# A change to a kernel

A Trainium2 kernel in raw Bass. Each change is traced through the code before it is run; then its result is given, and at the end why.

## The inputs

From the reference program:

~~~python
kernel_name = 'mk_xattn_ffn_d1_seqx_r8_1ece05'
~~~

The reference program's inputs, by name, type and shape:

~~~text
x: float32 [16, 256, 128]
ctx_768: float32 [16, 64, 96]
L0_xattn_Wq: float32 [128, 128]
L0_xattn_bq: float32 [128]
L0_xattn_Wk: float32 [96, 128]
L0_xattn_bk: float32 [128]
L0_xattn_Wv: float32 [96, 128]
L0_xattn_bv: float32 [128]
L0_xattn_Wo: float32 [128, 128]
L0_xattn_bo: float32 [128]
L0_ffn_gate_w: float32 [64, 128]
L0_ffn_gate_bias: float32 [64]
L0_ffn_eg_w: float32 [64, 64, 128]
L0_ffn_eu_w: float32 [64, 64, 128]
L0_ffn_ed_w: float32 [64, 128, 64]
L0_ffn_sg_w: float32 [128, 128]
L0_ffn_su_w: float32 [128, 128]
L0_ffn_sd_w: float32 [128, 128]
~~~

## The kernel

This version passes the check below. Parts that the changes do not touch are left out, as marked.

~~~python
from contextlib import ExitStack
import numpy as np
import concourse.bass as bass
from concourse import mybir
F32 = mybir.dt.float32
BF16 = mybir.dt.bfloat16
I32 = mybir.dt.int32
U32 = mybir.dt.uint32
ALU = mybir.AluOpType
ACT = mybir.ActivationFunctionType
AX = mybir.AxisListType
P = 128
B = 16
TPB = 2
TOK = TPB * P
KV = 64
D = 128
DC = 96
NH = 16
DH = D // NH
HP = NH // 2
VW = 2 * (DH + 1)
E = 64
INTER = 64
G = 8
TG = 4
TOPK = 6
QUAD = 4
SLOTS = 4
PAGES = E + B * TOK * TOPK // P
NQ = PAGES // QUAD
CODE, EXPERT, WEIGHT = D, D + 1, D + 2
PC = D + 3
FILL = B * TOK * TOPK // P // B
FIRST_FILL = PAGES % FILL
FILLS_AHEAD = 1 + (E - FIRST_FILL) // FILL + 1
NO_CODE = 1000000
SCALE = 1.0 / float(np.sqrt(DH))
EPS = 1e-5
BIG = 3.0e38
TAKEN = -1.0e38
ROUTE_STEPS = 20
PLACE_STEPS = 21
NCONST = 9
MADE = 12
def build(nc, x, ctx_rows, wq, bq, wk, bk, wv, bv, wo, bo, gate_w, gate_bias, eg, eu, ed, sg, su, sd, out, pages, results):
    with ExitStack() as ctx:
        def sb(name, shape, dt=F32):
            return ctx.enter_context(nc.sbuf_tensor(name, shape, dt))
        def ps(name, cols):
            return ctx.enter_context(nc.psum_tensor(name, [P, cols], F32))
        def sem(name):
            return ctx.enter_context(nc.semaphore(name))
        bank_s = [ps(f"bank_s{j}", 1024) for j in range(TPB)]
        bank_q = ps("bank_q", 512)
        bank_o = ps("bank_o", 512)
# ... lines 57 to 66 left out
        xb = sb("xb", [P, B * TPB, D])
        ident = sb("ident", [P, P])
        before = sb("before", [P, P])
# ... lines 70 to 97 left out
        st2 = sb("st2", [P, TPB, 6])
        mv2 = sb("mv2", [P, TPB, 2])
        ve2 = sb("ve2", [P, TPB])
        rstd2 = sb("rstd2", [P, TPB])
# ... lines 102 to 113 left out
        o_t = sb("o_t", [P, TOK])
        xn2 = sb("xn2", [P, TPB, D])
# ... lines 116 to 126 left out
        weight = sb("weight", [P, TPB, TOPK])
# ... lines 128 to 135 left out
        jump = sb("jump", [P, E])
        jumped = sb("jumped", [P, E])
# ... lines 138 to 142 left out
        place_i = [sb(f"place_i{t}", [P, TOPK], I32) for t in range(TPB)]
        payload = [sb(f"payload{t}", [P, TOPK, PC]) for t in range(TPB)]
        pg = [sb(f"pg{j}", [P, QUAD, PC]) for j in range(SLOTS)]
        codes = [sb(f"codes{j}", [P, QUAD], I32) for j in range(SLOTS)]
# ... lines 147 to 159 left out
        w_flat = w_gu[:, :, :].rearrange("p e i -> p (e i)")
        ys = [w_flat[:, j * 2 * TOPK * D:(j + 1) * 2 * TOPK * D].rearrange("p (t k h) -> p t k h", t=2, k=TOPK)
              for j in range(SLOTS)]
        x_first, x_rest, const_in, gate_in = sem("x_first"), sem("x_rest"), sem("const_in"), sem("gate_in")
# ... lines 164 to 168 left out
        st1_done, mv1_done, ve1_done, rstd1_done = sem("st1_done"), sem("mv1_done"), sem("ve1_done"), sem("rstd1_done")
        st2_done, mv2_done, ve2_done, rstd2_done = sem("st2_done"), sem("mv2_done"), sem("ve2_done"), sem("rstd2_done")
        xn_ready, xb_ready, xt_done, xts_ready = sem("xn_ready"), sem("xb_ready"), sem("xt_done"), sem("xts_ready")
        qkv_done, k_ready, q_ready = sem("qkv_done"), sem("k_ready"), sem("q_ready")
        kexp_ready, vblk_ready = sem("kexp_ready"), sem("vblk_ready")
        scores_done, mx_done, shifted, p_ready = sem("scores_done"), sem("mx_done"), sem("shifted"), sem("p_ready")
        pt_done, pt_ready, pv_done = sem("pt_done"), sem("pt_ready"), sem("pv_done")
        rsum_done, o_ready, ot_done, ot_ready = sem("rsum_done"), sem("o_ready"), sem("ot_done"), sem("ot_ready")
        wo_done, x2_done = sem("wo_done"), sem("x2_done")
        xn2_ready, x2t_done, x2t_ready = sem("xn2_ready"), sem("x2t_done"), sem("x2t_ready")
        logit_done, sig_ready, route, chosen_ready = sem("logit_done"), sem("sig_ready"), sem("route"), sem("chosen_ready")
        ranks_done, ranks_ready, placed = sem("ranks_done"), sem("ranks_ready"), sem("placed")
        payload_x, place_ready, code_ready, spared, digits_done, packed = sem("payload_x"), sem("place_ready"), sem("code_ready"), sem("spared"), sem("digits_done"), sem("packed")
        scattered = [sem(f"scattered{t}") for t in range(TPB)]
        wgu_done, wgu_ready, wd_done, wd_ready = sem("wgu_done"), sem("wgu_ready"), sem("wd_done"), sem("wd_ready")
# ... lines 184 to 187 left out
        sh_gate, sh_silu, sh_up, sh_ready, sh_done, sh_added = (sem("sh_gate"), sem("sh_silu"), sem("sh_up"), sem("sh_ready"),
                                                                sem("sh_done"), sem("sh_added"))
        ys_in = [sem(f"ys_in{j}") for j in range(SLOTS)]
        empty_zeroed, added, summed, out_done = sem("empty_zeroed"), sem("added"), sem("summed"), sem("out_done")
        x_v = x.rearrange("b (t p) h -> p (b t) h", p=P)
        out_v = out.rearrange("b (t p) h -> p (b t) h", p=P)
        eg_v = eg.rearrange("(w j a) i h -> w (a i) j h", j=2, a=2)
        eu_v = eu.rearrange("(w j a) i h -> w (a i) j h", j=2, a=2)
        ed_v = ed.rearrange("(w e) h i -> w h e i", e=4)
        fill_v = pages[FIRST_FILL * P:PAGES * P, :].rearrange("(k p r) c -> k p (r c)", p=P, r=FILL)
        quad_v = pages.rearrange("(q g p) c -> q p g c", g=QUAD, p=P)
        ys_v = results.rearrange("(t p k) h -> p t k h", p=P, k=TOPK)
        def line(ap):
            return ap.rearrange("(a n) -> a n", a=1)
        def col(ap):
            return ap.rearrange("(p a) -> p a", a=1)
        def stages(b):
            if not isinstance(b, int):
                return True, True, True, True, True
            return b + 2 < B, b + 1 < B, 0 <= b < B, 1 <= b <= B, 2 <= b
        def phase1(body):
            for b in range(-1, 3):
                body(b)
            return range(3, B - 3), range(B - 3, B + 2)
        block = ctx.enter_context(nc.Block())
        @block.sync
        def _(sp):
            def load_ctx(b):
                for half in range(2):
                    sp.dma_start(ctx_s[half * KV:(half + 1) * KV, :], ctx_rows[bass.ds(b, 1), :, :].rearrange(
                        "a s d -> (a s) d")).then_inc(ctx_in, 16)
            def load_raw(w):
                sp.dma_start(raw_w[:, 0:2, :], eg_v[bass.ds(w, 1), :, :, :].rearrange(
                    "a p j h -> (a p) j h")).then_inc(raw_in, 16)
                sp.dma_start(raw_w[:, 2:4, :], eu_v[bass.ds(w, 1), :, :, :].rearrange(
                    "a p j h -> (a p) j h")).then_inc(raw_in, 16)
                sp.dma_start(raw_w[:, 4:6, :].rearrange("p j (e i) -> p (j e) i", e=2), ed_v[
                    bass.ds(w, 1), :, :, :].rearrange("a h e i -> (a h) e i")).then_inc(raw_in, 16)
            def prefill(k):
                sp.wait_ge(prefilled, 16 * (k + 1))
                sp.dma_start(fill_v[bass.ds(k, 1), :, :].rearrange("k p c -> (k p) c"),
                             empty[:, :, :].rearrange("p r c -> p (r c)")).then_inc(prefilled, 16)
            def load_batch(b):
                sp.wait_ge(xt_done, b + 1)
                load_ctx(b + 1)
                sp.wait_ge(wd_done, b + 1)
                load_raw(b)
# ... lines 235 to 257 left out
            for t in range(TPB):
                sp.wait_ge(scattered[t], 16 * TOPK * B)
            def load_quads(i, first):
                for j in range(SLOTS):
                    q = i * SLOTS + j
                    if not first:
                        sp.wait_ge(code_ready, q - SLOTS + 1)
                    sp.dma_start(pg[j][:, :, :], quad_v[bass.ds(q, 1), :, :, :].rearrange(
                        "a p g c -> (a p) g c")).then_inc(page_in[j], 16)
            load_quads(0, True)
            with sp.Fori(1, NQ // SLOTS) as i:
                load_quads(i, False)
# ... lines 270 to 272 left out
            def load_results(i, first):
                for j in range(SLOTS):
                    n = i * SLOTS + j
                    if not first:
                        sp.wait_ge(summed, n - SLOTS + 1)
                    sp.dma_start(ys[j], ys_v[:, bass.ds(n * 2, 2), :, :]).then_inc(ys_in[j], 16)
            load_results(0, True)
            with sp.Fori(1, B // SLOTS) as i:
                load_results(i, False)
            sp.wait_ge(out_done, 16 * B)
        @block.gpsimd
        def _(pool):
# ... lines 285 to 302 left out
            pool.iota(iota_e[:, :], [[1, E]], base=0, channel_multiplier=0,
                      allow_small_or_imprecise_dtypes=True).then_inc(made, 1)
            pool.iota(base2[:, :], [[P, E]], base=2 * P, channel_multiplier=0,
                      allow_small_or_imprecise_dtypes=True).then_inc(made, 1)
            for t in range(TPB):
                pool.iota(payload[t][:, :, CODE].bitcast(I32), [[1, TOPK]], base=t * P * TOPK - TOK * TOPK,
                          channel_multiplier=TOPK).then_inc(made, 1)
            pool.memset(v_all[:, :, :, :], 0.0).then_inc(values_zeroed, 1)
            def rstd(n, mv_done, ve_done, rstd_done, mv, ve, r):
                pool.wait_ge(mv_done, TPB * (n + 1))
                pool.tensor_tensor(ve[:, :], mv[:, :, 1], eps_s[:, :], ALU.add).then_inc(ve_done, 1)
                pool.wait_ge(ve_done, n + 1)
                pool.tensor_tensor(r[:, :], ve[:, :], minus_half[:, :], ALU.pow).then_inc(rstd_done, 1)
            def add_biases(n):
                pool.wait_ge(xn_ready, TPB * (n + 1))
                xt = xb[:, bass.ds(TPB * n, TPB), :]
                pool.tensor_tensor(xt, xt, bias_s[:, :].unsqueeze(1).to_broadcast([P, TPB, D]), ALU.add).then_inc(xb_ready, 1)
            def expand_k(n):
                pool.wait_ge(k_ready, n + 1)
                pool.tensor_tensor(k_exp[:, :, :], k_t[:, :].unsqueeze(1).to_broadcast([P, NH, KV]),
                                   head_mask[:, :].unsqueeze(2).to_broadcast([P, NH, KV]),
                                   ALU.mult).then_inc(kexp_ready, 1)
            def wait_payload(n, t):
                if t == 0:
                    pool.wait_ge(spared, n)
                pool.wait_ge(place_ready, TPB * n + t + 1)
                pool.wait_ge(payload_x, TPB * n + t + 1)
                pool.wait_ge(prefilled, 16 * (n + FILLS_AHEAD))
            def scatter(t, ks=range(TOPK)):
                for k in ks:
                    pool.indirect_dma_start(out=pages[:, :], out_offset=bass.IndirectOffsetOnAxis(
                        ap=place_i[t][:, k:k + 1], axis=0), in_=payload[t][:, k, :], in_offset=None,
                        bounds_check=PAGES * P - 1, oob_is_err=False).then_inc(scattered[t], 16)
            def body(b):
                s0, s1, s2, s3, s4 = stages(b)
                if s0:
                    rstd(b + 2, mv1_done, ve1_done, rstd1_done, mv1, ve1, rstd1)
                if s1:
                    expand_k(b + 1)
                if s4:
                    wait_payload(b - 2, 0)
                    pool.tensor_tensor(spare[:, :], zeros[:, 0:1], zeros[:, 0:1], ALU.add).then_inc(spared, 1)
                    scatter(0, range(0, 4))
                if s3:
                    rstd(b - 1, mv2_done, ve2_done, rstd2_done, mv2, ve2, rstd2)
                if s4:
                    scatter(0, range(4, TOPK))
                    wait_payload(b - 2, 1)
                if s1:
                    if isinstance(b, int) and b == -1:
                        pool.wait_ge(bias_ready, 1)
                    add_biases(b + 1)
                if s4:
                    scatter(1)
            rstd(0, mv1_done, ve1_done, rstd1_done, mv1, ve1, rstd1)
            loop, last = phase1(body)
            with pool.Fori(loop.start, loop.stop) as b:
                body(b)
            for b in last:
                body(b)
            def quads(i):
                for j in range(SLOTS):
                    q = i * SLOTS + j
                    pool.wait_ge(code_ready, q + 1)
                    pool.wait_ge(y_ready, q + 1)
                    pool.wait_ge(spared, q + B)
                    pool.tensor_tensor(spare[:, :], zeros[:, 0:1], zeros[:, 0:1], ALU.add).then_inc(spared, 1)
                    for g in range(QUAD):
                        pool.indirect_dma_start(out=results[:, :], out_offset=bass.IndirectOffsetOnAxis(
                            ap=codes[j][:, g:g + 1], axis=0), in_=y_s[j][:, g, :], in_offset=None,
                            bounds_check=B * TOK * TOPK - 1, oob_is_err=False).then_inc(y_out[j], 16)
            with pool.Fori(0, NQ // SLOTS) as i:
                quads(i)
        @block.scalar
        def _(act):
            def copy(dst, src):
                return act.activation(dst, src, ACT.Copy)
            def transposed_x(n):
                act.wait_ge(xt_done, n + 1)
                copy(xn_t[:, :], bank_q[:, 0:TOK]).then_inc(xts_ready, 1)
                copy(ctx_t[:, :], bank_q[0:DC, TOK:TOK + P]).then_inc(xts_ready, 1)
            def evacuate_qk(n):
                act.wait_ge(qkv_done, n + 1)
                act.activation(k_t[:, :], bank_q[:, TOK:TOK + KV], ACT.Identity, bias=bk_s[:, 0:1]).then_inc(k_ready, 1)
                act.activation(q_t[:, :], bank_q[:, 0:TOK], ACT.Identity, bias=bqs_s[:, 0:1], scale=SCALE).then_inc(q_ready, 1)
            def transposed_x2(n):
                act.wait_ge(x2t_done, n + 1)
                copy(x2_t[:, :], bank_r[:, 0:TOK]).then_inc(x2t_ready, 1)
                copy(x_all[:, bass.ds(n * TOK, TOK)], bank_r[:, 0:TOK]).then_inc(x2t_ready, 1)
            def exps(b, j):
                act.wait_ge(shifted, TPB * b + j + 1)
                act.activation(p_s[:, j, :], p_s[:, j, :], ACT.Exp).then_inc(p_ready, 1)
            def copy_pt(b, j):
                act.wait_ge(pt_done, TPB * b + j + 1)
                copy(p_t[:, j, :], bank_s[j][:, :]).then_inc(pt_ready, 1)
            def sigmoid_exp(n):
                act.wait_ge(logit_done, n + 1)
                act.activation(sig[:, :, :].rearrange("p t e -> p (t e)"), bank_r[:, TOK:TOK + TPB * E], ACT.Exp,
                               scale=-1.0).then_inc(sig_ready, 1)
            def copy_ranks(n):
                act.wait_ge(ranks_done, n + 1)
                act.wait_ge(placed, PLACE_STEPS * TPB * n)
                copy(ranks[:, :, :, :].rearrange("p a t e -> p (a t e)"), bank_r[:, 0:TOK]).then_inc(ranks_ready, 1)
            def fill_payload(n, t):
                act.wait_ge(xn2_ready, TPB * n + t + 1)
                act.wait_ge(scattered[t], 16 * TOPK * n)
                copy(payload[t][:, :, 0:D], xn2[:, t, :].unsqueeze(1).to_broadcast([P, TOPK, D])).then_inc(payload_x, 1)
            def gate_up_weights(w):
                act.wait_ge(wgu_done, w + 2)
                copy(w_gu[:, bass.ds(4 * w, 4), :].rearrange("p e (u i) -> p u e i", u=2),
                     bank_w[:, :].rearrange("p (u e i) -> p u e i", u=2, e=4)).then_inc(wgu_ready, 1)
            def down_weights(w):
                act.wait_ge(wd_done, w + 2)
                for a in range(2):
                    copy(w_d[:, bass.ds(4 * w, 4), :].rearrange("p (j a) h -> p j a h", a=2)[:, :, a, :],
                         bank_w[a * INTER:(a + 1) * INTER, 0:2 * P].rearrange("p (j h) -> p j h", j=2)).then_inc(wd_ready, 1)
            def body(b):
                s0, s1, s2, s3, s4 = stages(b)
                if s4:
                    fill_payload(b - 2, 0)
                if s1:
                    transposed_x(b + 1)
                if s2:
                    exps(b, 0)
                if s4:
                    fill_payload(b - 2, 1)
                if s2:
                    exps(b, 1)
                if s1:
                    evacuate_qk(b + 1)
                if s3:
                    act.wait_ge(ot_done, b)
                    copy(o_t[:, :], bank_o[:, 0:TOK]).then_inc(ot_ready, 1)
                if s2:
                    copy_pt(b, 0)
                    copy_pt(b, 1)
                    gate_up_weights(b)
                if s3:
                    transposed_x2(b - 1)
                    sigmoid_exp(b - 1)
                if s2:
                    down_weights(b)
                if s3:
                    copy_ranks(b - 1)
            act.wait_ge(gwt_done, 1)
            copy(gw_t[:, :], bank_r[:, 0:E]).then_inc(gwt_ready, 1)
            act.wait_ge(dve_made, 2)
            act.wait_ge(const_in, 16 * NCONST)
            act.wait_ge(wgu_done, 1)
            copy(sg_t[:, :], bank_w[:, 0:P]).then_inc(wgu_ready, 1)
            copy(su_t[:, :], bank_w[:, P:2 * P]).then_inc(wgu_ready, 1)
            act.wait_ge(wd_done, 1)
            copy(sd_t[:, :], bank_w[:, 0:P]).then_inc(wd_ready, 2)
            loop, last = phase1(body)
            with act.Fori(loop.start, loop.stop) as b:
                body(b)
            for b in last:
                body(b)
            def page_x(q, j):
                act.wait_ge(pxt_done, q + 1)
                copy(pxt[j % 2][:, :], xt_ps[j % 2]).then_inc(pxt_ready, 1)
            def page_result(i, j, first):
                act.wait_ge(y_done, i * SLOTS + j + 1)
                if not first:
                    act.wait_ge(y_out[j], 16 * QUAD * i)
                act.wait_ge(code_ready, i * SLOTS + j + 1)
                for g in range(QUAD):
                    scaled = act.activation(y_s[j][:, g, :], bank_o[:, g * D:(g + 1) * D], ACT.Identity,
                                            scale=scales[j][:, g:g + 1])
                scaled.then_inc(y_ready, 1)
            def quads(i, first, last):
                for j in range(SLOTS):
# ... lines 475 to 483 left out
                    if j + 1 < SLOTS:
                        page_x(q + 1, j + 1)
                    elif not last:
                        page_x(q + 1, 0)
                    if j > 0:
                        page_result(i, j - 1, first)
                page_result(i, SLOTS - 1, first)
            page_x(0, 0)
            quads(0, True, False)
            with act.Fori(1, NQ // SLOTS - 1) as i:
                quads(i, False, False)
            quads(NQ // SLOTS - 1, False, True)
            def store(n):
                act.wait_ge(summed, n + 1)
                act.dma_start(out_v[:, bass.ds(n * TPB, TPB), :], xb[:, bass.ds(n * TPB, TPB), :]).then_inc(out_done, 16)
# ... lines 499 to 501 left out
        def _(dve):
# ... lines 503 to 511 left out
            def x_tile(i):
                return xb[:, bass.ds(i, 1), :].rearrange("p t h -> p (t h)")
            def stats(n, t, st, st_done):
                dve.bn_stats(st[:, t, :], x_tile(TPB * n + t)).then_inc(st_done, 1)
            def aggregate(st, mv, mv_done):
                for t in range(TPB):
                    dve.bn_aggr(mv[:, t, :], st[:, t, :]).then_inc(mv_done, 1)
            def normalize(n, dst, mv, r, r_done, ready):
                dve.wait_ge(r_done, n + 1)
                for t in range(TPB):
                    dve.tensor_scalar(dst[:, t, :], x_tile(TPB * n + t), mv[:, t, 0:1], r[:, t:t + 1],
                                      ALU.subtract, ALU.mult).then_inc(ready, 1)
            def maxima(b, j):
                dve.wait_ge(scores_done, TPB * b + j + 1)
                dve.tensor_reduce(mx[:, j, :], bank_s[j][:, :].rearrange("p (h k) -> p h k", k=KV), AX.X,
                                  ALU.max).then_inc(mx_done, 1)
            def shift(b, j):
                dve.wait_ge(mx_done, TPB * b + j + 1)
                dve.tensor_tensor(p_s[:, j, :].rearrange("p (h k) -> p h k", k=KV),
                                  bank_s[j][:, :].rearrange("p (h k) -> p h k", k=KV),
                                  mx[:, j, :].unsqueeze(2).to_broadcast([P, NH, KV]), ALU.subtract).then_inc(shifted, 1)
            def routing(n, fillers):
                at = {}
                def chained(name, ins):
                    at[name] = len(at) + 1
                    ins.then_inc(route, 1)
                def after(name):
                    dve.wait_ge(route, n * ROUTE_STEPS + at[name])
                def filler():
                    if fillers:
                        fillers.pop(0)()
                flat = lambda t: t[:, :, :].rearrange("p t e -> p (t e)")
                dve.wait_ge(sig_ready, n + 1)
                chained("one_more", dve.tensor_scalar(flat(sig), flat(sig), 1.0, None, ALU.add))
                filler()
                after("one_more")
                chained("sigmoid", dve.reciprocal(flat(score), flat(sig)))
                filler()
                after("sigmoid")
                chained("score", dve.tensor_tensor(score[:, :, :], score[:, :, :],
                                                   gb_s[:, :].unsqueeze(1).to_broadcast([P, TPB, E]), ALU.add))
                after("score")
                chained("groups", dve.tensor_reduce(grp[:, :, 0:G], score[:, :, :].rearrange("p t (g e) -> p t g e", g=G),
                                                    AX.X, ALU.max))
                after("groups")
                filler()
                for t in range(TPB):
                    chained(("top_groups", t), dve.max(grp_top[:, t, :], grp[:, t, :]))
                filler()
                after(("top_groups", 1))
                filler()
                for t in range(TPB):
                    chained(("kept", t), dve.match_replace(grp_rep[:, t, :], grp_top[:, t, :], grp[:, t, :], -BIG))
                for t in range(TPB):
                    after(("kept", t))
                    chained(("masked", t), dve.scalar_tensor_tensor(
                        out=msk[:, t, 0:E].rearrange("p (g e) -> p g e", g=G),
                        in0=grp_rep[:, t, 0:G].unsqueeze(2).to_broadcast([P, G, E // G]), scalar=TAKEN,
                        in1=score[:, t, :].rearrange("p (g e) -> p g e", g=G), op0=ALU.is_lt, op1=ALU.mult))
                filler()
                after(("masked", 1))
                filler()
                for t in range(TPB):
                    chained(("top", t), dve.max(top[:, t, :], msk[:, t, :]))
                after(("top", 1))
                chained("sum", dve.tensor_reduce(wsum[:, :], top[:, :, 8 - TOPK:8], AX.X, ALU.add))
                for t in range(TPB):
                    chained(("chosen", t), dve.match_replace(msk_rep[:, t, :], top[:, t, :], msk[:, t, :], -BIG))
                    chained(("index", t), dve.max_index(top_at[:, t, :], top[:, t, :], msk[:, t, :]))
                after("sum")
                chained("divisor", dve.tensor_scalar(wsum[:, :], wsum[:, :], 1e-8, None, ALU.add))
                after(("chosen", 1))
                dve.tensor_scalar(chosen[:, :, :], msk_rep[:, :, 0:E], TAKEN, None, ALU.is_lt).then_inc(chosen_ready, 1)
                after("divisor")
                chained("factor", dve.reciprocal(wsum[:, :], wsum[:, :]))
                after("factor")
                chained("weight", dve.tensor_tensor(weight[:, :, :], top[:, :, 8 - TOPK:8],
                                                    wsum[:, :].unsqueeze(2).to_broadcast([P, TPB, TOPK]), ALU.mult))
                assert len(at) == ROUTE_STEPS
            def find_places(n, t, late, between={}):
                at = {}
                base = PLACE_STEPS * (TPB * n + t)
                def chained(name, ins):
                    at[name] = len(at) + 1
                    ins.then_inc(placed, 1)
                    if name in between:
                        between[name]()
                def after(name):
                    dve.wait_ge(placed, base + at[name])
                dve.wait_ge(ranks_ready, n + 1)
                if not (isinstance(n, int) and n == 0 and t == 0):
                    dve.wait_ge(placed, base - TOPK)
                chained("filled_to", dve.tensor_tensor(filled_to[:, :], ranks[:, 1, t, :], fill[:, :], ALU.add))
                chained("rank", dve.tensor_tensor(rank[:, :], ranks[:, 0, t, :], fill[:, :], ALU.add))
                late()
                dve.wait_ge(scattered[t], 16 * TOPK * n)
                chained("expert", dve.tensor_copy(payload[t][:, :, EXPERT].bitcast(U32), top_at[:, t, 8 - TOPK:8]))
                chained("expert_f", dve.tensor_copy(expert_f[t][:, :], top_at[:, t, 8 - TOPK:8]))
                after("filled_to")
                chained("opens", dve.tensor_scalar(opens[:, :], filled_to[:, :], float(P), None, ALU.is_gt))
                chained("weight", dve.tensor_copy(payload[t][:, :, WEIGHT], weight[:, t, :]))
                code = payload[t][:, :, CODE].bitcast(I32)
                chained("code", dve.tensor_scalar(code, code, TOK * TOPK, None, ALU.add))
                after("rank")
                chained("row_here", dve.scalar_tensor_tensor(out=row[:, :], in0=rank[:, :], scalar=-2.0 * P, in1=base2[:, :],
                                                             op0=ALU.add, op1=ALU.add))
                after("opens")
                chained("pages", dve.tensor_tensor_scan(next_page[t][:, :], opens[:, :], zeros[:, :],
                                                        next_page[1 - t][:, E - 1:E], ALU.add, ALU.add))
                chained("fill", dve.scalar_tensor_tensor(out=fill[:, :], in0=opens[:, :], scalar=-float(P),
                                                         in1=filled_to[:, :], op0=ALU.mult, op1=ALU.add))
                after("pages")
                chained("jump", dve.scalar_tensor_tensor(out=jump[:, :], in0=next_page[t][:, :], scalar=float(P),
                                                         in1=base2[:, :], op0=ALU.mult, op1=ALU.subtract))
                after("jump")
                chained("jumped", dve.scalar_tensor_tensor(out=jumped[:, :], in0=rank[:, :], scalar=float(P), in1=jump[:, :],
                                                           op0=ALU.is_ge, op1=ALU.mult))
                chained("move", dve.scalar_tensor_tensor(out=move[:, :], in0=jump[:, :], scalar=float(P), in1=opens[:, :],
                                                         op0=ALU.add, op1=ALU.mult))
                after("jumped")
                chained("row", dve.tensor_tensor(row[:, :], row[:, :], jumped[:, :], ALU.add))
                after("move")
                chained("base2", dve.tensor_tensor(base2[:, :], base2[:, :], move[:, :], ALU.add))
                after("row")
                for k in range(TOPK):
                    chained(("pick", k), dve.scalar_tensor_tensor(
                        out=picked[:, k, :], in0=iota_e[:, :], scalar=expert_f[t][:, k:k + 1], in1=row[:, :],
                        op0=ALU.is_equal, op1=ALU.mult, accum_out=place[t][:, k:k + 1]))
                assert len(at) == PLACE_STEPS
            def places_to_int(n, t):
                dve.wait_ge(placed, PLACE_STEPS * (TPB * n + t + 1))
                dve.tensor_copy(place_i[t][:, :], place[t][:, :]).then_inc(place_ready, 1)
            def v_block(n, h):
                dve.wait_ge(q_ready, n + 1)
                rows = slice(h * KV, (h + 1) * KV)
                dve.tensor_copy(v_all[rows, bass.ds(n, 1), :, h * (DH + 1):h * (DH + 1) + DH].rearrange("p b a d -> p (b a) d"),
                                bank_q[rows, TOK + KV:TOK + KV + D].rearrange("p (a h d) -> p a h d", h=2, d=DH)[
                                    :, :, h, :]).then_inc(vblk_ready, 1)
            pv = bank_o[:, 0:TPB * HP * VW].rearrange("p (h e) -> p h e", e=DH + 1)
            def sum_inverse(b):
                dve.wait_ge(pv_done, b + 1)
                dve.reciprocal(rsum[:, :], pv[:, :, DH]).then_inc(rsum_done, 1)
            def divide_by_sum(b):
                dve.wait_ge(rsum_done, b + 1)
                dve.tensor_tensor(o_s[:, :, :], pv[:, :, 0:DH], rsum[:, :].unsqueeze(2).to_broadcast([P, TPB * NH, DH]),
                                  ALU.mult).then_inc(o_ready, 1)
            def add_attention(b):
                dve.wait_ge(wo_done, b + 1)
                dve.wait_ge(xb_ready, b + 1)
                xt = xb[:, bass.ds(TPB * b, TPB), :]
                dve.tensor_tensor(xt, bank_o[:, TOK:2 * TOK].rearrange("p (t h) -> p t h", h=D), xt, ALU.add).then_inc(x2_done, 1)
            def residual_stats(n):
                for t in range(TPB):
                    stats(n, t, st2, st2_done)
            def first_stats(n, t):
                if t == 0:
                    dve.wait_ge(mv1_done, TPB * n)
                stats(n, t, st1, st1_done)
            def body(b):
                s0, s1, s2, s3, s4 = stages(b)
                if s1:
                    dve.wait_ge(xt_done, b + 1)
                    normalize(b + 1, xn, mv1, rstd1, rstd1_done, xn_ready)
                if s2:
                    maxima(b, 0)
                    shift(b, 0)
                    maxima(b, 1)
                    shift(b, 1)
                if s0:
                    dve.wait_ge(st1_done, TPB * (b + 3))
                    dve.wait_ge(xn_ready, TPB * (b + 2))
                if s3:
                    sum_inverse(b - 1)
                if s0:
                    aggregate(st1, mv1, mv1_done)
                if s3:
                    divide_by_sum(b - 1)
                if s4:
                    find_places(b - 2, 0, lambda: None)
                if s3:
                    add_attention(b - 1)
                if s4:
                    find_places(b - 2, 1, lambda: places_to_int(b - 2, 0), {
                        "weight": lambda: dve.wait_ge(x2_done, b),
                        "code": lambda: residual_stats(b - 1),
                        "jump": lambda: dve.wait_ge(st2_done, TPB * b),
                        "jumped": lambda: aggregate(st2, mv2, mv2_done)} if s3 else {})
                elif s3:
                    dve.wait_ge(x2_done, b)
                    residual_stats(b - 1)
                    dve.wait_ge(st2_done, TPB * b)
                    aggregate(st2, mv2, mv2_done)
                if s4:
                    places_to_int(b - 2, 1)
                if s3:
                    dve.wait_ge(payload_x, TPB * (b - 1))
                    dve.wait_ge(x2t_done, b - 1)
                    normalize(b - 1, xn2, mv2, rstd2, rstd2_done, xn2_ready)
                nothing = lambda: None
                fillers = [nothing, nothing]
                if not isinstance(b, int) or b + 3 < B:
                    fillers += [lambda: first_stats(b + 3, 0), nothing, lambda: first_stats(b + 3, 1)]
                if s1:
                    fillers += [lambda: v_block(b + 1, 0), lambda: v_block(b + 1, 1)]
                if s3:
                    routing(b - 1, fillers)
                for step in fillers:
                    step()
            dve.wait_ge(x_first, 16)
            for t in range(TPB):
                stats(0, t, st1, st1_done)
            dve.wait_ge(st1_done, TPB)
            aggregate(st1, mv1, mv1_done)
            dve.tensor_copy(before_h[:, :], before[:, :])
            dve.wait_ge(const_in, 16 * NCONST)
            dve.tensor_scalar(bqs_s[:, :], bq_s[:, :], SCALE, None, ALU.mult).then_inc(dve_made, 1)
            dve.tensor_scalar(bv_rep[:, :], wo_s[:, :], 0.0, bv_s[:, 0:1], ALU.mult, ALU.add).then_inc(bvrep_ready, 1)
            dve.wait_ge(bias_done, 1)
            dve.tensor_tensor(bias_s[:, :], bank_o[:, 0:D], bo_s[:, :], ALU.add).then_inc(bias_ready, 1)
            dve.wait_ge(values_zeroed, 1)
            dve.memset(v_all[0:KV, :, :, DH:DH + 1], 1.0)
            dve.memset(v_all[KV:P, :, :, VW - 1:VW], 1.0)
            dve.wait_ge(x_rest, 16)
            dve.wait_ge(mv1_done, TPB)
# ... lines 736 to 742 left out
            def pack_experts(i, j, n):
                dve.wait_ge(page_in[j], 16 * (i + 1))
                if not (isinstance(n, int) and n == 0):
                    dve.wait_ge(packed, n)
                dve.tensor_tensor(digits[:, :], pg[j][0:1, :, EXPERT].bitcast(I32), digit[:, :], ALU.mult).then_inc(digits_done, 1)
                dve.wait_ge(digits_done, n + 1)
                with nc.allow_low_precision(reason="whole numbers below 2 ** 24 are exact in float32"):
                    dve.tensor_reduce(expert_i[j][:, :], digits[:, :], AX.X, ALU.add).then_inc(packed, 1)
            def quads(i, first, last):
                for j in range(SLOTS):
# ... lines 753 to 760 left out
                    if j + 1 < SLOTS:
                        pack_experts(i, j + 1, q + 1)
                    elif not last:
                        pack_experts(i + 1, 0, q + 1)
                    if j == 2:
# ... lines 766 to 783 left out
            def combine(i, first):
                for j in range(SLOTS):
                    n = i * SLOTS + j
                    dve.wait_ge(ys_in[j], 16 * (i + 1))
                    if not (first and j == 0):
                        dve.wait_ge(summed, n)
                    dve.tensor_reduce(routed[:, :, :], ys[j].rearrange("p t k h -> p t h k"), AX.X, ALU.add).then_inc(added, 1)
                    dve.wait_ge(added, n + 1)
                    xt = xb[:, bass.ds(TPB * n, TPB), :]
                    dve.tensor_tensor(xt, routed[:, :, :], xt, ALU.add).then_inc(summed, 1)
# ... lines 794 to 797 left out
        def _(pe):
            def transposes(outs, ins, done):
                for o, i in zip(outs, ins):
                    k = i.shape[0]
                    last = pe.transpose(o, i, ident[0:k, 0:k])
                last.then_inc(done, 1)
            def mm(dst, w, v):
                return pe.matmul(dst, w, v, start=True, stop=True)
            def transpose_x(n):
                pe.wait_ge(xn_ready, TPB * (n + 1))
                pe.wait_ge(ctx_in, 32 * (n + 1))
                pe.wait_ge(q_ready, n)
                pe.wait_ge(vblk_ready, 2 * n)
                transposes([bank_q[:, t * P:(t + 1) * P] for t in range(TPB)] + [bank_q[0:DC, TOK:TOK + P]],
                           [xn[:, t, :] for t in range(TPB)] + [ctx_s[:, :]], xt_done)
            def project(n):
                pe.wait_ge(xts_ready, 2 * (n + 1))
                mm(bank_q[:, 0:TOK], wq_s[:, :], xn_t[:, :])
                mm(bank_q[:, TOK:TOK + KV], wk_s[:, :], ctx_t[:, 0:KV])
                mm(bank_q[:, TOK + KV:TOK + KV + D], ctx_t[:, :], wv_s[:, :]).then_inc(qkv_done, 1)
            def transpose_x2(n):
                pe.wait_ge(xn2_ready, TPB * (n + 1))
                pe.wait_ge(ranks_ready, n)
                transposes([bank_r[:, t * P:(t + 1) * P] for t in range(TPB)], [xn2[:, t, :] for t in range(TPB)], x2t_done)
            def logits(n):
                pe.wait_ge(x2t_ready, 2 * (n + 1))
                for t in range(TPB):
                    last = mm(bank_r[:, TOK + t * E:TOK + (t + 1) * E], x2_t[:, t * P:(t + 1) * P], gw_t[:, :])
                last.then_inc(logit_done, 1)
            def count_choosers(n):
                pe.wait_ge(chosen_ready, n + 1)
                m = chosen[:, :, :].rearrange("p t e -> p (t e)")
                mm(bank_r[:, 0:TPB * E], before_h[:, :], m)
                mm(bank_r[:, TPB * E:2 * TPB * E], ones_h[:, :], m).then_inc(ranks_done, 1)
            def gate_up_weights(w, slots):
                pe.wait_ge(raw_in, 48 * (w + 1))
                pe.wait_ge(wd_ready, 2 * w)
                transposes([bank_w[:, i * P:(i + 1) * P] for i in range(len(slots))], [raw_w[:, s, :] for s in slots], wgu_done)
            def down_weights(w):
                pe.wait_ge(wgu_ready, w + 2)
                transposes([bank_w[:, i * P:(i + 1) * P] for i in range(2)], [raw_w[:, 4 + i, :] for i in range(2)], wd_done)
            def scores(b, j):
                pe.wait_ge(q_ready, b + 1)
                pe.wait_ge(kexp_ready, b + 1)
                pe.wait_ge(pt_ready, TPB * b)
                for half in range(2):
                    last = mm(bank_s[j][:, half * 512:(half + 1) * 512], q_t[:, j * P:(j + 1) * P],
                              k_exp[:, half * HP:(half + 1) * HP, :].rearrange("p h k -> p (h k)"))
                last.then_inc(scores_done, 1)
            def transpose_p(b, j):
                pe.wait_ge(p_ready, TPB * b + j + 1)
                transposes([bank_s[j][:, a * P:(a + 1) * P] for a in range(HP)],
                           [p_s[:, j, a * P:(a + 1) * P] for a in range(HP)], pt_done)
            def values(b, j):
                pe.wait_ge(pt_ready, TPB * b + j + 1)
                for a in range(HP):
                    at = (j * HP + a) * VW
                    last = mm(bank_o[:, at:at + VW], p_t[:, j, a * P:(a + 1) * P],
                              v_all[:, bass.ds(b, 1), a, :].rearrange("p b d -> p (b d)"))
                return last
            def body(b):
                s0, s1, s2, s3, s4 = stages(b)
                if s1:
                    transpose_x(b + 1)
                if s3:
                    pe.wait_ge(vblk_ready, 2 * b)
                    pe.wait_ge(x2_done, b - 1)
                    values(b - 1, 0)
                    values(b - 1, 1).then_inc(pv_done, 1)
                if s1:
                    project(b + 1)
                if s2:
                    transpose_p(b, 0)
                if s3:
                    pe.wait_ge(o_ready, b)
                    o_flat = o_s[:, :, :].rearrange("p h d -> p (h d)")
                    transposes([bank_o[:, t * P:(t + 1) * P] for t in range(TPB)],
                               [o_flat[:, t * P:(t + 1) * P] for t in range(TPB)], ot_done)
                if s2:
                    transpose_p(b, 1)
                if s3:
                    pe.wait_ge(ot_ready, b)
                    for t in range(TPB):
                        last = mm(bank_o[:, TOK + t * D:TOK + (t + 1) * D], o_t[:, t * P:(t + 1) * P], wo_s[:, :])
                    last.then_inc(wo_done, 1)
                if s2:
                    gate_up_weights(b + 1, (0, 1, 2, 3))
                if s1:
                    scores(b + 1, 0)
                if s3:
                    transpose_x2(b - 1)
                if s1:
                    scores(b + 1, 1)
                if s3:
                    logits(b - 1)
                if s2:
                    down_weights(b + 1)
                if s3:
                    count_choosers(b - 1)
            pe.wait_ge(made, MADE)
            pe.wait_ge(gate_in, 16)
            transposes([bank_r[:, 0:E]], [gw_raw[:, :]], gwt_done)
            pe.wait_ge(bvrep_ready, 1)
            mm(bank_o[:, 0:D], bv_rep[:, :], wo_s[:, :]).then_inc(bias_done, 1)
            gate_up_weights(0, (0, 2))
            pe.wait_ge(wgu_ready, 2)
            transposes([bank_w[:, 0:P]], [raw_w[:, 4, :]], wd_done)
            pe.wait_ge(gwt_ready, 1)
            pe.wait_ge(bias_ready, 1)
            loop, last = phase1(body)
            with pe.Fori(loop.start, loop.stop) as b:
                body(b)
            for b in last:
                body(b)
            def page_x(i, j):
                pe.wait_ge(page_in[j], 16 * (i + 1))
                transposes([xt_ps[j % 2][:, g * P:(g + 1) * P] for g in range(QUAD)], [pg[j][:, g, 0:D] for g in range(QUAD)],
                           pxt_done)
            def experts(j):
                v = nc.values_load(expert_i[j][0:1, 0:1], engines=(mybir.EngineType.PE,), min_val=0, max_val=E ** QUAD - 1,
                                   skip_runtime_bounds_check_because="it packs four results of max_index over E experts")
                return [(v // E ** g) % E for g in range(QUAD)]
            def gate_up(q, j, e):
                pe.wait_ge(pxt_ready, q + 1)
                for g in range(QUAD):
                    last = mm(gu_ps[j % 2][:, g * P:(g + 1) * P], pxt[j % 2][:, g * P:(g + 1) * P],
                              w_gu[:, bass.ds(e[g], 1), :].rearrange("p e i -> p (e i)"))
                last.then_inc(gu_done, 1)
            def transpose_h(q, j, first):
                pe.wait_ge(h_ready, q + 1)
                if not first:
                    pe.wait_ge(ht_ready, q)
                transposes([bank_q[:, g * P:(g + 1) * P] for g in range(QUAD // 2)],
                           [h_s[j % 2][:, 2 * g:2 * g + 2, :].rearrange("p g i -> p (g i)") for g in range(QUAD // 2)], ht_done)
            def down(q, j, e, first):
                pe.wait_ge(ht_ready, q + 1)
                if not first:
                    pe.wait_ge(y_ready, q)
                for g in range(QUAD):
                    last = mm(bank_o[:, g * D:(g + 1) * D], h_t[j % 2][:, g, :],
                              w_d[:, bass.ds(e[g], 1), :].rearrange("p e h -> p (e h)"))
                last.then_inc(y_done, 1)
            def quads(i, first, last):
# ... lines 941 to 943 left out
                for j in range(SLOTS):
# ... lines 945 to 950 left out
                    if j + 1 < SLOTS:
                        page_x(i, j + 1)
                    elif not last:
                        page_x(i + 1, 0)
                    if j > 0:
# ... lines 956 to 968 left out
            pe.wait_ge(pt_ready, TPB * B)
            pe.wait_ge(x2_done, B)
            pe.wait_ge(ranks_ready, B)
            pe.wait_ge(wd_ready, 2 * (B + 1))
# ... lines 973 to 978 left out
INPUTS = ["x", "ctx_768", "L0_xattn_Wq", "L0_xattn_bq", "L0_xattn_Wk", "L0_xattn_bk", "L0_xattn_Wv", "L0_xattn_bv",
          "L0_xattn_Wo", "L0_xattn_bo", "L0_ffn_gate_w", "L0_ffn_gate_bias", "L0_ffn_eg_w", "L0_ffn_eu_w",
          "L0_ffn_ed_w", "L0_ffn_sg_w", "L0_ffn_su_w", "L0_ffn_sd_w"]
def kernel(**inputs):
# ... lines 983 to 986 left out
    for name in INPUTS:
        a = np.ascontiguousarray(inputs[name])
        arrays[f"in_{name}"] = a
        args.append(nc.dram_tensor(f"in_{name}", a.shape, mybir.dt.from_np(a.dtype), kind="ExternalInput").ap())
    args.append(nc.dram_tensor("out_x", (B, TOK, D), F32, kind="ExternalOutput").ap())
    args.append(nc.dram_tensor("pages", (PAGES * P, PC), F32, kind="Internal").ap())
    args.append(nc.dram_tensor("results", (B * TOK * TOPK, D), F32, kind="Internal").ap())
# ... lines 994 to 996 left out
~~~

## The check

Each version is built for the chip and then run in the instruction-level simulator with its race detector on. The run must end, and the outputs must be finite and agree with the reference within bounds. A version can fail by a data race, a semaphore race, a deadlock, NaN or inf, wrong values, a read of memory that it has not written, or a refusal by the build. The simulator fills memory that was never written with NaN and refuses most reads of bytes that still belong to an earlier tile.

## Change 1, to the kernel above

~~~diff
--- before.py
+++ after.py
@@ -203,12 +203,12 @@
             return ap.rearrange("(p a) -> p a", a=1)
         def stages(b):
             if not isinstance(b, int):
-                return True, True, True, True, True
-            return b + 2 < B, b + 1 < B, 0 <= b < B, 1 <= b <= B, 2 <= b
+                return True, True, True, True, True, True
+            return 0 <= b + 2 < B, b + 1 < B, 0 <= b < B, 1 <= b <= B, 2 <= b <= B + 1, 3 <= b
         def phase1(body):
-            for b in range(-1, 3):
+            for b in range(-1, 4):
                 body(b)
-            return range(3, B - 3), range(B - 3, B + 2)
+            return range(4, B - 3), range(B - 3, B + 3)
         block = ctx.enter_context(nc.Block())
         @block.sync
         def _(sp):
@@ -334,20 +334,18 @@
                         ap=place_i[t][:, k:k + 1], axis=0), in_=payload[t][:, k, :], in_offset=None,
                         bounds_check=PAGES * P - 1, oob_is_err=False).then_inc(scattered[t], 16)
             def body(b):
-                s0, s1, s2, s3, s4 = stages(b)
+                s0, s1, s2, so, s3, s4 = stages(b)
                 if s0:
                     rstd(b + 2, mv1_done, ve1_done, rstd1_done, mv1, ve1, rstd1)
+                if s3:
+                    rstd(b - 2, mv2_done, ve2_done, rstd2_done, mv2, ve2, rstd2)
                 if s1:
                     expand_k(b + 1)
                 if s4:
-                    wait_payload(b - 2, 0)
+                    wait_payload(b - 3, 0)
                     pool.tensor_tensor(spare[:, :], zeros[:, 0:1], zeros[:, 0:1], ALU.add).then_inc(spared, 1)
-                    scatter(0, range(0, 4))
-                if s3:
-                    rstd(b - 1, mv2_done, ve2_done, rstd2_done, mv2, ve2, rstd2)
-                if s4:
-                    scatter(0, range(4, TOPK))
-                    wait_payload(b - 2, 1)
+                    scatter(0)
+                    wait_payload(b - 3, 1)
                 if s1:
                     if isinstance(b, int) and b == -1:
                         pool.wait_ge(bias_ready, 1)
@@ -417,33 +415,34 @@
                     copy(w_d[:, bass.ds(4 * w, 4), :].rearrange("p (j a) h -> p j a h", a=2)[:, :, a, :],
                          bank_w[a * INTER:(a + 1) * INTER, 0:2 * P].rearrange("p (j h) -> p j h", j=2)).then_inc(wd_ready, 1)
             def body(b):
-                s0, s1, s2, s3, s4 = stages(b)
+                s0, s1, s2, so, s3, s4 = stages(b)
                 if s4:
-                    fill_payload(b - 2, 0)
+                    fill_payload(b - 3, 0)
                 if s1:
                     transposed_x(b + 1)
                 if s2:
                     exps(b, 0)
                 if s4:
-                    fill_payload(b - 2, 1)
+                    fill_payload(b - 3, 1)
                 if s2:
                     exps(b, 1)
                 if s1:
                     evacuate_qk(b + 1)
-                if s3:
-                    act.wait_ge(ot_done, b)
-                    copy(o_t[:, :], bank_o[:, 0:TOK]).then_inc(ot_ready, 1)
                 if s2:
                     copy_pt(b, 0)
                     copy_pt(b, 1)
+                if s3:
+                    transposed_x2(b - 2)
+                if so:
+                    act.wait_ge(ot_done, b)
+                    copy(o_t[:, :], bank_o[:, 0:TOK]).then_inc(ot_ready, 1)
+                if s3:
+                    sigmoid_exp(b - 2)
+                if s2:
                     gate_up_weights(b)
-                if s3:
-                    transposed_x2(b - 1)
-                    sigmoid_exp(b - 1)
-                if s2:
                     down_weights(b)
                 if s3:
-                    copy_ranks(b - 1)
+                    copy_ranks(b - 2)
             act.wait_ge(gwt_done, 1)
             copy(gw_t[:, :], bank_r[:, 0:E]).then_inc(gwt_ready, 1)
             act.wait_ge(dve_made, 2)
@@ -668,45 +667,48 @@
                     dve.wait_ge(mv1_done, TPB * n)
                 stats(n, t, st1, st1_done)
             def body(b):
-                s0, s1, s2, s3, s4 = stages(b)
+                s0, s1, s2, so, s3, s4 = stages(b)
+                if s3:
+                    dve.wait_ge(x2_done, b - 1)
                 if s1:
                     dve.wait_ge(xt_done, b + 1)
                     normalize(b + 1, xn, mv1, rstd1, rstd1_done, xn_ready)
+                if s3:
+                    residual_stats(b - 2)
                 if s2:
                     maxima(b, 0)
                     shift(b, 0)
-                    maxima(b, 1)
-                    shift(b, 1)
                 if s0:
                     dve.wait_ge(st1_done, TPB * (b + 3))
                     dve.wait_ge(xn_ready, TPB * (b + 2))
                 if s3:
-                    sum_inverse(b - 1)
+                    dve.wait_ge(st2_done, TPB * (b - 1))
+                if s2:
+                    maxima(b, 1)
                 if s0:
                     aggregate(st1, mv1, mv1_done)
                 if s3:
+                    aggregate(st2, mv2, mv2_done)
+                if s2:
+                    shift(b, 1)
+                if s4:
+                    find_places(b - 3, 0, lambda: None)
+                if s3:
+                    dve.wait_ge(payload_x, TPB * (b - 2))
+                    dve.wait_ge(x2t_done, b - 2)
+                    normalize(b - 2, xn2, mv2, rstd2, rstd2_done, xn2_ready)
+                if so:
+                    sum_inverse(b - 1)
+                if s4:
+                    places_to_int(b - 3, 0)
+                if so:
                     divide_by_sum(b - 1)
                 if s4:
-                    find_places(b - 2, 0, lambda: None)
-                if s3:
+                    find_places(b - 3, 1, lambda: None)
+                if so:
                     add_attention(b - 1)
                 if s4:
-                    find_places(b - 2, 1, lambda: places_to_int(b - 2, 0), {
-                        "weight": lambda: dve.wait_ge(x2_done, b),
-                        "code": lambda: residual_stats(b - 1),
-                        "jump": lambda: dve.wait_ge(st2_done, TPB * b),
-                        "jumped": lambda: aggregate(st2, mv2, mv2_done)} if s3 else {})
-                elif s3:
-                    dve.wait_ge(x2_done, b)
-                    residual_stats(b - 1)
-                    dve.wait_ge(st2_done, TPB * b)
-                    aggregate(st2, mv2, mv2_done)
-                if s4:
-                    places_to_int(b - 2, 1)
-                if s3:
-                    dve.wait_ge(payload_x, TPB * (b - 1))
-                    dve.wait_ge(x2t_done, b - 1)
-                    normalize(b - 1, xn2, mv2, rstd2, rstd2_done, xn2_ready)
+                    places_to_int(b - 3, 1)
                 nothing = lambda: None
                 fillers = [nothing, nothing]
                 if not isinstance(b, int) or b + 3 < B:
@@ -714,7 +716,7 @@
                 if s1:
                     fillers += [lambda: v_block(b + 1, 0), lambda: v_block(b + 1, 1)]
                 if s3:
-                    routing(b - 1, fillers)
+                    routing(b - 2, fillers)
                 for step in fillers:
                     step()
             dve.wait_ge(x_first, 16)
@@ -856,10 +858,10 @@
                               v_all[:, bass.ds(b, 1), a, :].rearrange("p b d -> p (b d)"))
                 return last
             def body(b):
-                s0, s1, s2, s3, s4 = stages(b)
+                s0, s1, s2, so, s3, s4 = stages(b)
                 if s1:
                     transpose_x(b + 1)
-                if s3:
+                if so:
                     pe.wait_ge(vblk_ready, 2 * b)
                     pe.wait_ge(x2_done, b - 1)
                     values(b - 1, 0)
@@ -868,32 +870,30 @@
                     project(b + 1)
                 if s2:
                     transpose_p(b, 0)
-                if s3:
+                    transpose_p(b, 1)
+                if s3:
+                    transpose_x2(b - 2)
+                if s2:
+                    gate_up_weights(b + 1, (0, 1, 2, 3))
+                if so:
                     pe.wait_ge(o_ready, b)
                     o_flat = o_s[:, :, :].rearrange("p h d -> p (h d)")
                     transposes([bank_o[:, t * P:(t + 1) * P] for t in range(TPB)],
                                [o_flat[:, t * P:(t + 1) * P] for t in range(TPB)], ot_done)
-                if s2:
-                    transpose_p(b, 1)
-                if s3:
+                if s3:
+                    logits(b - 2)
+                if so:
                     pe.wait_ge(ot_ready, b)
                     for t in range(TPB):
                         last = mm(bank_o[:, TOK + t * D:TOK + (t + 1) * D], o_t[:, t * P:(t + 1) * P], wo_s[:, :])
                     last.then_inc(wo_done, 1)
-                if s2:
-                    gate_up_weights(b + 1, (0, 1, 2, 3))
                 if s1:
                     scores(b + 1, 0)
-                if s3:
-                    transpose_x2(b - 1)
-                if s1:
                     scores(b + 1, 1)
-                if s3:
-                    logits(b - 1)
                 if s2:
                     down_weights(b + 1)
                 if s3:
-                    count_choosers(b - 1)
+                    count_choosers(b - 2)
             pe.wait_ge(made, MADE)
             pe.wait_ge(gate_in, 16)
             transposes([bank_r[:, 0:E]], [gw_raw[:, :]], gwt_done)
~~~

### Trace

**Step 1, the hunks.**
- `stages`/`phase1`: a sixth flag `so`; s3 becomes 2..B+1, s4 becomes 3 and up; peeled head -1..3, loop 4..12, tail 13..18.
- gpsimd: `rstd(b - 2, ...)` moves up; scatters serve b-3 and `scatter(0)` is whole. Touches mv2, ve2, rstd2, payload, place_i, spared, scattered.
- scalar: payloads for b-3; `copy_pt` moves ahead of the o_t copy; `transposed_x2`, `sigmoid_exp` and `copy_ranks` are for b-2; `gate_up_weights` is later. Touches bank_s, bank_r, bank_o, bank_w.
- vector: residual statistics for b-2 come early, `find_places` is for b-3, attention stays b-1, and the `between` hooks go.
- vector: `routing(b - 2, fillers)`.
- tensor: values and output projection under `so`; `transpose_x2`, `logits` and `count_choosers` for b-2; both `transpose_p` together.

**Step 2, trip counts.** With B=16, `so` runs b=1..16 (attention 0..15), s3 runs b=2..17 (b-2 = 0..15), s4 runs b=3..18 (b-3 = 0..15). Each covers 16 batches once. In the loop, b=4..12 has all six flags true by value: b+2<=14, b+1<=13. `find_places` needs an int 0 for its `n == 0` exception; that is b=3, which is peeled. `spared` gets 16 increments, which matches `spared, q + B`. Prefill at n=15 needs 15+7=22 fills; 252/12=21 plus one earlier is 22.

**Step 3, does the residual path read xb early?** `add_attention(n)` brings x2_done to n+1. Body b waits `x2_done, b - 1`, so `add_attention(b-2)`, issued in body b-1, is complete. `residual_stats(b-2)` then brings st2_done to 2(b-1), the value of `dve.wait_ge(st2_done, TPB * (b - 1))`. At b=2 this is 2; at b=17 it is 32. The reads of xb and st2 are both covered.

**Step 4, mv2, rstd2 and st2 overwritten?** `aggregate(st2)` in body b overwrites mv2, read by `normalize(b-3)` in body b-1. No xn2_ready wait stands there on VectorE. However `routing(b-3)` waited `sig_ready` b-2, which follows logits, x2t_ready, x2t_done and xn2_ready of b-3. That chain proves the read finished. st2's earlier reader finished before mv2_done, which precedes rstd2_done, which `normalize` awaited. The pool writes rstd2 only after the new mv2_done, issued after that.

**Step 5, xn2.** `normalize(b-2)` overwrites xn2. Its readers are the fills and transpose of b-3. `payload_x, TPB * (b - 2)` is the count after both fills of b-3; `x2t_done, b - 2` covers the transpose. At b=2 both are 0. Does ScalarE reach fill 1 first? It sits behind `exps(b, 0)`, which needs `shift(b, 0)`, issued earlier on VectorE. It also waits `scattered[1]` at 96(b-3), from pool body b-1. No cycle.

**Step 6, places.** `find_places(b-3, t)` needs ranks_ready b-2, made by `copy_ranks(b-3)` in scalar body b-1. `copy_ranks(b-2)` waits placed 42(b-2), which is reached after both halves of `find_places(b-3)` in vector body b, so ranks is not overwritten early. top_at and weight come from `routing(b-3)`, one body earlier. Is the weight write, which nothing waits by name, complete? chosen_ready precedes it, so ranks_ready does not prove it; `after("filled_to")`, before the weight copy, waits on an instruction issued after it on the FIFO VectorE. The Trainium skill warns that a same-engine read needs a semaphore or an intervening operation; here is such a semaphore. The next overwrite in `routing(b-2)` comes after `places_to_int(b-3, 1)`, whose placed wait covers all readers.

**Step 7, place_i and payload.** `places_to_int(b-3, 0)` is now outside `late`. place_i[0]'s previous scatter finished, since `find_places(..., 0)` waited `scattered[0], 16 * TOPK * n`. place[t] and expert_f[t] are per t. The scatter waits place_ready and payload_x for its own n and t. Merging six scatters needs nothing more, and the count stays 96 per batch.

**Step 8, PSUM.** The Trainium skill on PSUM says any two engines in one bank and quadrant collide.
- bank_o: values wait `x2_done, b - 1`; then pv_done, o_ready, ot_done, ot_ready, wo_done, x2_done hand it over one engine at a time. Values use columns 0..287 and wo 256..511, but the chain is serial.
- bank_r: transpose waits `ranks_ready, b-2`, satisfied by `copy_ranks(b-3)`; logits wait both copies, 2(b-1); `count_choosers` waits chosen_ready, which follows the sigmoid's read.
- bank_s: scores(b+1) wait `pt_ready, 2(b+1)`, both copies.
- bank_w: gate-up waits wd_ready 2(b+1), down waits wgu_ready b+3, both produced by scalar in that order.
- bank_q: transpose_x waits q_ready and vblk_ready as printed.

**Step 9, cyclic waits in a middle trip, b=5.** Vector: normalize(6), stats(3), maxima/shift, aggregates. Its scores came from tensor body 4. Pool then does rstd(7), rstd(3), expand_k(6) and waits for place_ready of batch 2. Vector: find_places(2,0), normalize(3) needs rstd2_done 4, made before the pool's payload wait. Tensor: transpose_x(6), values(4), project(6), both transpose_p(5), transpose_x2(3), gate-up(6), o transposes, logits(3), wo(4). Scalar: evacuate, copy_pt, transposed_x2(3), o_t copy, sigmoid_exp(3), gate-up(5), down(5). Each scalar wait is met by a tensor step that needs only earlier scalar steps: logits need the x2 copies, wo needs the o_t copy. `divide_by_sum(4)` needs values(4), already issued. `add_attention(4)` needs wo(4), issued after logits(3), which needs nothing later on vector. Routing(3) needs sigmoid_exp(3); count_choosers and copy_ranks then close the trip. Moving `gate_up_weights(b)` behind the sigmoid only delays down_weights(6).

**Step 10, tail.** b=16 runs attention 15, residual 14, places 13. b=17 waits x2_done 16, then residual and routing 15, with places 14. b=18 does places 15: ranks_ready 16 came from b=17, and fill_payload(15) has xn2_ready 32. The post-loop tensor waits (`x2_done, B`, `ranks_ready, B`) are met.

**Step 11, unseen.** Lines 235 to 257 (sync loops) and 736 to 742 are left out; if the sync queue uses `phase1`, its range has moved. The printed lines show no sync wait tied to the later stages before the final scattered counts.

**Step 12, weighing.** Every shifted index matches its count, and no engine order forms a cycle. The riskiest new access is the early `aggregate` over mv2 without its own wait, closed by `dve.wait_ge(sig_ready, n + 1)` in the previous routing. The forecast is a pass, with residual doubt on the unseen sync loop.

Verdict before the run: it passes the check (chance of passing: 87 in 100).

### Result

The version passed the check.

## Why change 1 passed

A near version failed with a data race:

~~~text
RaceCondition: Single-core race (core 0)
READ(xb) without proper synchronization with prior op WRITE(xb) which is DVE instruction #52, but this READ is only synchronized with DVE instructions through #51.
Prior Instruction I-1486 : DVE TensorTensor wait:S[xb_ready]>=1 out=[dt.float32@xb_set:[[4096, 128], [1, 256]]] in=[dt.float32@bank_o_set+256:[[512, 128], [1, 256]], dt.float32@xb_set:[[4096, 128], [1, 256]]] op=AluOpType.add  update:S[x2_done]++1
Current Instruction I-1498 : DVE BNStats out=[dt.float32@st2_set:[[12, 128], [1, 6]]] in=[dt.float32@xb_set:[[4096, 128], [1, 128]]]  update:S[st2_done]++1
~~~

From that version to this one:

~~~diff
--- before.py
+++ after.py
@@ -669,4 +669,6 @@
             def body(b):
                 s0, s1, s2, so, s3, s4 = stages(b)
+                if s3:
+                    dve.wait_ge(x2_done, b - 1)
                 if s1:
                     dve.wait_ge(xt_done, b + 1)
~~~

The place most likely to break was `residual_stats(b - 2)`, moved to the head of the vector body. It reads through `x_tile` the xb bytes that `add_attention` wrote in the previous body, on the same engine. `stats` has no wait of its own. What keeps it right is the pair `if s3:` / `dve.wait_ge(x2_done, b - 1)` at the start of the body: `add_attention(b - 2)` brings `x2_done` to b-1.

The near version lacks only those two lines. Its message names the pair: I-1486, the TensorTensor that adds bank_o into xb and updates `x2_done`, and I-1498, a BNStats reading xb, "only synchronized with DVE instructions through #51" while the write is #52. I-1486 waits for `xb_ready` at 1, so it is `add_attention(0)` and the reader belongs to batch 0, body b=2, where the wait asks for 1.

The rule comes from the message, and the Trainium skill's VectorE page agrees: issue order on VectorE does not make a same-engine read-after-write safe; a semaphore is one way that does. In the earlier kernel `dve.wait_ge(x2_done, b)`, as the "weight" hook or in the `elif` branch, stood before `residual_stats(b - 1)`. Whether the near version would read stale data on a chip was not run.

The trace in hindsight. Right, and by the real cause: step 3 names the read of xb and closes it with `x2_done` at b-1; its value 2 for `st2_done` at b=2 recounts.

Step 6 is right on the weight copy: `filled_to` is issued after routing's "weight", and its semaphore is awaited before the copy.

Step 12 ranks as riskiest "the early `aggregate` over mv2 without its own wait"; the near run shows the xb read of step 3 as the one that broke.

Step 11 left open the sync lines, which are left out; the pass settles that doubt for the simulator.

To carry over. When a re-pipelining moves a VectorE read into the next loop body, check that a wait that covers the write (here one on the writer's semaphore, with the count for that batch) or an explicit drain still stands before it, even when the writer is an earlier VectorE instruction.
